# Adding the negated softmax maximum to the transposed scores by matmuls inside PSUM, in place of a DMA into an operand row

A Trainium2 kernel in raw Bass, reviewed for correctness before it was run.

## The reference

~~~python
import numpy as np
import jax
import jax.numpy as jnp
def _softmax(x, axis=-1):
    return jax.nn.softmax(x, axis=axis)
def _gelu(x):
    return jax.nn.gelu(x, approximate=True)
def _silu(x):
    return jax.nn.silu(x)
def _sigmoid(x):
    return jax.nn.sigmoid(x)
def _layernorm(x, axis=-1, eps=1e-05):
    m = jnp.mean(x, axis=axis, keepdims=True)
    v = jnp.var(x, axis=axis, keepdims=True)
    return (x - m) / jnp.sqrt(v + eps)
def _scatter_add(tgt, idx, src, axis=0):
    return tgt.at[idx].add(src)
def _segment_sum(src, seg, n):
    return jax.ops.segment_sum(src, seg, n)
kernel_name = 'mk_pixart_resid_d1_seqx_r8_6f2fb1'
def setup_inputs(seed: int=0):
    np.random.seed(seed)
    _w = jnp.asarray
    def _rec_inputs():
        import jax
        import jax.numpy as jnp
        _rk = jax.random.key(seed)
        x = -0.0002928 + 1 * jax.random.normal(jax.random.fold_in(_rk, 1), (16, 128, 256), jnp.float32)
        _lenS = 128 - jax.random.randint(jax.random.fold_in(_rk, 7), (16,), 0, max(1, 128 // 4) + 1, jnp.int32)
        _lenS2 = 128 - jax.random.randint(jax.random.fold_in(_rk, 8), (16,), 0, max(1, 128 // 4) + 1, jnp.int32)
        _ctx_2048P = jax.random.normal(jax.random.fold_in(_rk, 11), (16, 16, 256), jnp.float32)
        _ctx_2048c = jax.random.dirichlet(jax.random.fold_in(_rk, 511), 0.3 * jnp.ones((16,), jnp.float32), (16, 128))
        _ctx_2048t = jnp.einsum('bsk,bkd->bsd', _ctx_2048c, _ctx_2048P)
        _ctx_2048t = _ctx_2048t * jax.lax.rsqrt(jnp.mean(jnp.square(_ctx_2048t)) + 1e-12) * 0.953939
        ctx_2048 = -1.39393e-06 + 0.999914 * (_ctx_2048t + 0.3 * jax.random.normal(jax.random.fold_in(_rk, 611), (16, 128, 256), jnp.float32))
        itok_B_779_1933 = jax.random.randint(jax.random.fold_in(_rk, 12), (16,), 779, 1934, jnp.int32)
        return (x, ctx_2048, itok_B_779_1933)
    x, ctx_2048, itok_B_779_1933 = _rec_inputs()
    def _L0_xcond_setup():
        import jax, jax.numpy as jnp
        import numpy as np
        NUM_HEADS = 8
        HEAD_DIM = 64
        AVG_K_LENGTH = 20
        SCALE = 1.0 / (HEAD_DIM ** 0.5 * float(np.log(AVG_K_LENGTH)))
        key = jax.random.key(seed)
        k1, k2, k3, k4 = jax.random.split(key, 4)
        B, HD, LQ, LK = (4, NUM_HEADS * HEAD_DIM, 256, 256)
        q = jax.random.normal(k1, (B, HD, LQ), dtype=jnp.float32)
        k = jax.random.normal(k2, (B, HD, LK), dtype=jnp.float32)
        v = jax.random.normal(k3, (B, HD, LK), dtype=jnp.float32)
        k_length = jax.random.randint(k4, (B,), 64, LK + 1, dtype=jnp.int32)
        return {'q': q, 'k': k, 'v': v, 'k_length': k_length}
    _L0_xcond_all = _L0_xcond_setup()
    _L0_xcond_in = {k: v for k, v in _L0_xcond_all.items() if k in ()}
    del _L0_xcond_all
    def _L0_ffn_setup():
        import jax, jax.numpy as jnp
        import numpy as np
        E, K = (12, 3)
        B, S, H, I = (2, 256, 256, 640)
        def _forward(x, Wr, br, w1, b1, w2, b2, Wp1, bp1, Wp2, bp2):
            logits = jnp.einsum('bsh,he->bse', x, Wr) + br
            probs = jax.nn.softmax(logits, axis=-1)
            top_vals, top_idx = jax.lax.top_k(probs, K)
            ew = jax.nn.softmax(top_vals, axis=-1)
            out = jnp.zeros_like(x)
            for e in range(E):
                sel = top_idx == e
                mask = sel.any(axis=-1)
                cnt = sel.sum()
                w_e = jnp.sum(jnp.where(sel, ew, 0.0)) / jnp.maximum(cnt, 1).astype(ew.dtype)
                h = jax.nn.relu(jnp.einsum('bsh,hi->bsi', x, w1[e]) + b1[e])
                h = jnp.einsum('bsi,ih->bsh', h, w2[e]) + b2[e]
                out = out + mask[..., None].astype(x.dtype) * (w_e * h)
            pooled = out.mean(axis=1)
            phi = jax.nn.sigmoid(jax.nn.relu(pooled @ Wp1 + bp1) @ Wp2 + bp2)
            phi_mask = (phi > 0.7).astype(out.dtype)[:, :, None]
            return out * (1.0 - phi_mask * 0.8)
        key = jax.random.key(seed)
        ks = jax.random.split(key, 8)
        sH = np.float32(1.0 / np.sqrt(H))
        sI = np.float32(1.0 / np.sqrt(I))
        sH2 = np.float32(1.0 / np.sqrt(H // 2))
        return {'hidden_states': jax.random.normal(ks[0], (B, S, H), jnp.float32), 'Wr': jax.random.normal(ks[1], (H, E), jnp.float32) * sH, 'br': jnp.zeros((E,), jnp.float32), 'w1': jax.random.normal(ks[2], (E, H, I), jnp.float32) * sH, 'b1': jnp.zeros((E, I), jnp.float32), 'w2': jax.random.normal(ks[3], (E, I, H), jnp.float32) * sI, 'b2': jnp.zeros((E, H), jnp.float32), 'Wp1': jax.random.normal(ks[4], (H, H // 2), jnp.float32) * sH, 'bp1': jnp.zeros((H // 2,), jnp.float32), 'Wp2': jax.random.normal(ks[5], (H // 2, 1), jnp.float32) * sH2, 'bp2': jnp.zeros((1,), jnp.float32)}
    _L0_ffn_all = _L0_ffn_setup()
    _L0_ffn_in = {k: v for k, v in _L0_ffn_all.items() if k in ('Wr', 'br', 'w1', 'b1', 'w2', 'b2', 'Wp1', 'bp1', 'Wp2', 'bp2')}
    del _L0_ffn_all
    return {'x': x, 'ctx_2048': ctx_2048, 'itok_B_779_1933': itok_B_779_1933, 'L0_ffn_Wr': _L0_ffn_in['Wr'], 'L0_ffn_br': _L0_ffn_in['br'], 'L0_ffn_w1': _L0_ffn_in['w1'], 'L0_ffn_b1': _L0_ffn_in['b1'], 'L0_ffn_w2': _L0_ffn_in['w2'], 'L0_ffn_b2': _L0_ffn_in['b2'], 'L0_ffn_Wp1': _L0_ffn_in['Wp1'], 'L0_ffn_bp1': _L0_ffn_in['bp1'], 'L0_ffn_Wp2': _L0_ffn_in['Wp2'], 'L0_ffn_bp2': _L0_ffn_in['bp2']}
def reference(x, ctx_2048, itok_B_779_1933, L0_ffn_Wr, L0_ffn_br, L0_ffn_w1, L0_ffn_b1, L0_ffn_w2, L0_ffn_b2, L0_ffn_Wp1, L0_ffn_bp1, L0_ffn_Wp2, L0_ffn_bp2):
    import jax
    import jax.numpy as jnp
    def _L0_xcond_ref(q, k, v, k_length):
        import jax, jax.numpy as jnp
        import numpy as np
        NUM_HEADS = 8
        HEAD_DIM = 64
        AVG_K_LENGTH = 20
        SCALE = 1.0 / (HEAD_DIM ** 0.5 * float(np.log(AVG_K_LENGTH)))
        b, hd, lq = q.shape
        lk = k.shape[-1]
        d = hd // NUM_HEADS
        qh = q.reshape(b, NUM_HEADS, d, lq)
        kh = k.reshape(b, NUM_HEADS, d, lk)
        vh = v.reshape(b, NUM_HEADS, d, lk)
        s = SCALE * jnp.log(k_length.astype(jnp.float32))[:, None, None, None]
        attn = jnp.einsum('bhdq,bhdk->bhqk', qh, kh)
        attn = jax.nn.softmax(s * attn, axis=-1)
        out = jnp.einsum('bhqk,bhdk->bhdq', attn, vh)
        return out.reshape(b, hd, lq)
    def _L0_ffn_ref(hidden_states, Wr, br, w1, b1, w2, b2, Wp1, bp1, Wp2, bp2):
        import jax, jax.numpy as jnp
        import numpy as np
        E, K = (12, 3)
        B, S, H, I = (2, 256, 256, 640)
        def _forward(x, Wr, br, w1, b1, w2, b2, Wp1, bp1, Wp2, bp2):
            logits = jnp.einsum('bsh,he->bse', x, Wr) + br
            probs = jax.nn.softmax(logits, axis=-1)
            top_vals, top_idx = jax.lax.top_k(probs, K)
            ew = jax.nn.softmax(top_vals, axis=-1)
            out = jnp.zeros_like(x)
            for e in range(E):
                sel = top_idx == e
                mask = sel.any(axis=-1)
                cnt = sel.sum()
                w_e = jnp.sum(jnp.where(sel, ew, 0.0)) / jnp.maximum(cnt, 1).astype(ew.dtype)
                h = jax.nn.relu(jnp.einsum('bsh,hi->bsi', x, w1[e]) + b1[e])
                h = jnp.einsum('bsi,ih->bsh', h, w2[e]) + b2[e]
                out = out + mask[..., None].astype(x.dtype) * (w_e * h)
            pooled = out.mean(axis=1)
            phi = jax.nn.sigmoid(jax.nn.relu(pooled @ Wp1 + bp1) @ Wp2 + bp2)
            phi_mask = (phi > 0.7).astype(out.dtype)[:, :, None]
            return out * (1.0 - phi_mask * 0.8)
        return _forward(hidden_states, Wr, br, w1, b1, w2, b2, Wp1, bp1, Wp2, bp2)
    x = x + _L0_xcond_ref(_layernorm(x, axis=-1), ctx_2048, ctx_2048, itok_B_779_1933)
    x = x + _L0_ffn_ref(_layernorm(x, axis=-1), L0_ffn_Wr, L0_ffn_br, L0_ffn_w1, L0_ffn_b1, L0_ffn_w2, L0_ffn_b2, L0_ffn_Wp1, L0_ffn_bp1, L0_ffn_Wp2, L0_ffn_bp2)
    return x
_drawn_inputs = setup_inputs
def setup_inputs(seed=0):
    import zlib
    import numpy as np
    out = dict(_drawn_inputs(seed))
    spreads = {'L0_ffn_br': (0.0, 0.1),
     'L0_ffn_b1': (0.0, 0.272),
     'L0_ffn_b2': (0.0, 0.1),
     'L0_ffn_bp1': (0.0, 0.1)}
    factors = {}
    for name, (base, spread) in spreads.items():
        noise = np.random.default_rng([zlib.crc32(name.encode()), seed]).standard_normal(out[name].shape)
        drawn = base * np.exp(spread * noise) if base else spread * noise
        out[name] = jnp.asarray(drawn.astype(out[name].dtype))
    for name, factor in factors.items():
        out[name] = (out[name] * factor).astype(out[name].dtype)
    return out
~~~

## The kernel before

This version passed the check below.

Parts that the change does not touch are left out, as marked.

~~~python
import math
import concourse.bass as bass
from concourse import mybir
from contextlib import ExitStack
F32 = mybir.dt.float32
F16 = mybir.dt.float16
I32 = mybir.dt.int32
U16 = mybir.dt.uint16
ALU = mybir.AluOpType
ACT = mybir.ActivationFunctionType
AX = mybir.AxisListType
B, S, D = 16, 128, 256
HEADS, HD = 8, 16
PAIRS = HEADS // 2
E, TOPK, I = 12, 3, 640
KC, IC = D // 128, I // 128
EPS = 1e-5
SCALE = 1.0 / (64 ** 0.5 * math.log(20))
WS = 64.0
LEAD = 3
HALF = 128
SLOTS = 2 * HALF
TILES = B * S * TOPK // SLOTS + E - 1
CH = B * TOPK
def build(nc, x, ctx_in, klen, Wr, br, w1, b1, w2, b2, Wp1, bp1, Wp2, bp2, out):
    st = ExitStack()
    with st:
        def sb(name, shape, dt):
            return st.enter_context(nc.sbuf_tensor(name, shape, dt))
        def sem(name):
            return st.enter_context(nc.semaphore(name))
        parts_dram = nc.dram_tensor("qk_parts", (B, 2, 128, 4, D), F16, kind="Internal").ap()
        acc_dram = [nc.dram_tensor(f"acc{p}", (B * S + HALF, D), F32, kind="Internal").ap() for p in range(2)]
        xn2_dram = nc.dram_tensor("xn2", (B * S + 128, 2, D), F16, kind="Internal").ap()
# ... lines 35 to 46 left out
        idx_all = sb("idx_all", [128, B, TOPK], F32)
        mask = sb("mask", [128, B, E], F16)
        seen = sb("seen", [128, B + 1, E], F16)
        iota_e = sb("iota_e", [128, E], F32)
        def view(t, dt, first, shape, letters):
# ... lines 52 to 62 left out
            return part.rearrange(f"p ({names}) -> p {names}", **dict(zip(letters[1:], shape[1:])))
        qkop = sb("qkop", [128, 2, 2, 2, PAIRS, D], F16)
        qop, kop = qkop[:, 0], qkop[:, 1]
        prob = sb("prob", [128, 2, PAIRS, KC, D], F32)
        mixed = sb("mixed", [128, 2 * KC * PAIRS * 64 + 2 * D], F32)
        vst = view(mixed, F32, 0, (2, KC, PAIRS, 2, 32), "rcjgd")
        qkf = view(mixed, F32, 2 * KC * PAIRS * 64, (2, D), "xf")
        ones32 = sb("ones32", [128, 2, 32], F32)
        wstage = sb("wstage", [128, 2, KC * I], F32)
        parts = sb("parts", [128, 4, D], F16)
        ctx_k = sb("ctx_k", [128, 2, D], F32)
        ctx_v = sb("ctx_v", [128, 2, D], F32)
        att = sb("att", [128, D], F32)
        xn2 = sb("xn2s", [128, D], F32)
        xn2T = sb("xn2T", [128, KC, 128], F32)
        xn2hl = sb("xn2hl", [128, 2, D], F16)
        negm = sb("negm", [128, 2, PAIRS, 2], F16)
        negmT = sb("negmT", [8, 2, 128], F16)
        wr_s = sb("wr_s", [128, KC, E], F32)
        br_s = sb("br_s", [128, E], F32)
        klen_i = sb("klen_i", [128, B], I32)
        klen_f = sb("klen_f", [128, B], F32)
        lnk = sb("lnk", [128, B], F32)
        bn1 = sb("bn1", [128, 6], F32)
        mv1 = sb("mv1", [128, 2, 2], F32)
        rs1 = sb("rs1", [128, 2], F32)
        bn2 = sb("bn2", [128, 6], F32)
        mv2 = sb("mv2", [128, 2, 2], F32)
        rs2 = sb("rs2", [128, 2], F32)
        vpe = sb("vpe", [128, 2], F32)
# ... lines 93 to 106 left out
        sidx = [sb(f"sidx{p}", [128, 2], I32) for p in range(2)]
        at_slot = view(prob, F16, 0, (CH, HALF), "ks")
        tile_cmp = view(prob, F32, CH * HALF // 2, (TILES + 1, E), "te")
        at_tile = view(wstage, F16, 0, (CH, 2 * TILES), "kt")
        oh_val = view(wstage, F32, CH * TILES, (B, TOPK, E), "bce")
        lexp = view(parts, F32, 0, (B, E), "be")
        iota_s = view(parts, F16, 2 * 2 * B * E, (HALF,), "s")
        prefix = view(parts, F32, B * E, (B, E), "be")
        small = view(ctx_v, F32, 0, (10, CH), "nk")
# ... lines 116 to 118 left out
        y = view(prob, F32, 4 * D + 2 * KC * SLOTS, (2, 2, D), "rvf")
        hid_hi = view(wstage, F16, 0, (2, IC, SLOTS), "ris")
        hid_lo = view(mixed, F16, 0, (2, IC, SLOTS), "ris")
        sum_w = view(xn2, F32, 0, (128,), "k")
        mean_w = view(xn2, F32, 128, (2 * B - 1,), "k")
        pooledT = view(xn2, F32, 160, (KC, B), "kb")
        z1T = view(xn2, F32, 192, (B,), "b")
        factor = view(xn2, F32, 208, (B,), "b")
        pooled_s = view(xn2T, F32, 0, (D,), "f")
        acc_s = [view(t, F32, 0, (B, D), "bd") for t in (prob, qkop)]
        wp1_s = view(parts, F32, 0, (KC, 128), "kj")
        b1s = att[0:E * IC, 0:128]
        zeros = hid[:].rearrange("p i s -> p (i s)")[:, 0:D]
        bank = [st.enter_context(nc.psum_tensor(f"bank{i}", [128, 512], F32)) for i in range(8)]
        sq = bank[0:2]
        sk = bank[2:4]
        av = bank[4:6]
        misc_a, misc_b = bank[6], bank[7]
        negm_ps = misc_a[:, 0:64].bitcast(F16)
        passed = sem("passed")
        pool_const, dve_const = sem("pool_const"), sem("dve_const")
        klen_loaded, tables_loaded = sem("klen_loaded"), sem("tables_loaded")
        exp_warm = sem("exp_warm")
        x_first, x_rest = sem("x_first"), sem("x_rest")
        klen_float, lnk_ready = sem("klen_float"), sem("lnk_ready")
        ctxk_loaded = [sem("ctxk_even"), sem("ctxk_odd")]
        ctxv_loaded = [sem("ctxv_even"), sem("ctxv_odd")]
        bn1_ready, mv1_ready = sem("bn1_ready"), sem("mv1_ready")
        ve1_ready, rs1_ready = sem("ve1_ready"), sem("rs1_ready")
        qkf_ready, hi_ready, lo_ready = sem("qkf_ready"), sem("hi_ready"), sem("lo_ready")
        parts_stored = sem("parts_stored")
        qk_loaded = [[sem(f"qk_loaded{p}{g}") for g in range(2)] for p in range(2)]
        sq_ready, max_ready = sem("sq_ready"), sem("max_ready")
        negm_turned, negm_copied = sem("negm_turned"), sem("negm_copied")
        negm_loaded = [sem("negm_loaded0"), sem("negm_loaded1")]
        v_turned, v_ready = sem("v_turned"), sem("v_ready")
        sk_ready, prob_ready = sem("sk_ready"), sem("prob_ready")
        av_ready, rden_ready, att_ready = sem("av_ready"), sem("rden_ready"), sem("att_ready")
        x1_ready = sem("x1_ready")
        bn2_ready, mv2_ready = sem("bn2_ready"), sem("mv2_ready")
        ve2_ready, rs2_ready, xn2_ready = sem("ve2_ready"), sem("rs2_ready"), sem("xn2_ready")
        hi2_ready, lo2_ready, xn2_stored = sem("hi2_ready"), sem("lo2_ready"), sem("xn2_stored")
        xn2_turned, xn2T_ready = sem("xn2_turned"), sem("xn2T_ready")
        lg_summed, lg_ready, top_ready = sem("lg_summed"), sem("lg_ready"), sem("top_ready")
        idx_ready, idxf_ready, oh_ready = sem("idx_ready"), sem("idxf_ready"), sem("oh_ready")
        kept_ready = sem("kept_ready")
        mask_ready, seen_ready = sem("mask_ready"), sem("seen_ready")
# ... lines 166 to 208 left out
        STEPS = ["triangle", "cnt", "full", "tiles", "tri_tiles", "end", "base", "prefix", "oh_val", "pos", "pos_i",
# ... lines 210 to 224 left out
        LAST = 2
        ROUTE_AT = [(), (), (), (), (0,), (1,), (2,), (3, 4, 5, 6)]
        BY_POOL = (0,)
# ... lines 228 to 234 left out
        BY_ACT = 6
        QB = B // 4
# ... lines 237 to 249 left out
        def _(sp):
# ... lines 251 to 259 left out
            def store_parts(b):
                wait_alone(sp, lo_ready, b + 1)
                sp.dma_start(parts_dram[b, 0].rearrange("p (r t) f -> p r (t f)", r=2),
                             parts[:, 0:2].rearrange("p t f -> p (t f)").unsqueeze(1).to_broadcast([128, 2, 2 * D])
                             ).then_inc(parts_stored, 16)
                sp.dma_start(parts_dram[b, 1, :, 0:2, :], parts[:, 2:4, :]).then_inc(parts_stored, 16)
                sp.dma_start(parts_dram[b, 1, :, 2:4, :], parts[:, 3:1:-1, :]).then_inc(parts_stored, 16)
            def load_ctx_k(b, par):
                wait_alone(sp, qkf_ready, 2 * b - 2)
                sp.dma_start(ctx_k[:, par, :], ctx_in[b]).then_inc(ctxk_loaded[par], 16)
            def load_qk(b, par, g):
                wait_alone(sp, parts_stored, 48 * b + 48)
                wait_alone(sp, sk_ready, 8 * (b - 2) + 4 * g + 4)
                for i, dst in ((0, qop), (1, kop)):
                    src = parts_dram[b, i].rearrange("(j g d) t f -> g (d t) j f", g=2, d=HD)[g]
                    sp.dma_start(dst[0:64, par, g], src).then_inc(qk_loaded[par][g], 16)
            def load_negm(b, par, g):
                wait_alone(sp, negm_copied, 2 * b + g + 1)
                sp.dma_start(qop[64:65, par, g].rearrange("o j (c q) -> o (j c) q", c=2),
                             negmT[0:8, g, :]).then_inc(negm_loaded[g], 16)
            def weights(b, i):
                wait_alone(sp, wlo_ready[i], 2 * b)
                src = (w1, w2)[i][bass.ds(b, 1)].rearrange("o (c p) i -> p (o c) i", p=128)
                sp.dma_start(wstage[:, i, :].rearrange("p (c i) -> p c i", c=(KC, IC)[i]), src).then_inc(w_loaded[i], 16)
            def iteration(b, par):
                if has(b + LEAD + 1):
                    load_ctx_k(b + LEAD + 1, par)
                if has(b + 2):
                    wait_alone(sp, v_turned, b + 1)
                    sp.dma_start(ctx_v[:, par, :], ctx_in[b + 2]).then_inc(ctxv_loaded[par], 16)
                if has(b):
                    load_negm(b, par, 1)
                if has(b + 1, 1, E):
                    weights(b + 1, 0)
                if has(b + 2):
                    load_qk(b + 2, par, 0)
                if has(b - 2):
                    wait_alone(sp, hi2_ready, b - 1)
                    wait_alone(sp, lo2_ready, b - 1)
                    sp.dma_start(xn2_dram[bass.ds((b - 2) * S, S)], xn2hl[:]).then_inc(xn2_stored, 16)
                if has(b + LEAD):
                    store_parts(b + LEAD)
                if has(b + 1):
                    load_negm(b + 1, 1 - par, 0)
                if has(b + 1, 1, E):
                    weights(b + 1, 1)
                if has(b + 2):
                    load_qk(b + 2, par, 1)
                if has(b, 0, B + 1):
                    for a in acc_dram:
                        sp.dma_start(a[bass.ds(b * HALF, HALF)], zeros).then_inc(zeros_stored, 16)
                if isinstance(b, int) and b == E:
                    sp.dma_start(xn2_dram[B * S:B * S + HALF].rearrange("p h f -> p (h f)"),
                                 zeros.bitcast(F16)).then_inc(pads_stored, 16)
                    sp.dma_start(pred[:, 0:1], bp1.rearrange("(p o) -> p o", o=1)).then_inc(pred_loaded, 16)
                    sp.dma_start(pred[:, 1:2], Wp2).then_inc(pred_loaded, 16)
                    sp.dma_start(pred[:, 2:3], bp2.partition_broadcast(128)).then_inc(pred_loaded, 16)
            store_parts(0)
            for g in range(2):
                load_qk(0, 0, g)
            sp.wait_ge(zeros_set, 2)
            load_ctx_k(2, 0)
            store_parts(1)
            load_ctx_k(3, 1)
            for g in range(2):
                load_qk(1, 1, g)
            load_negm(0, 0, 0)
            weights(0, 0)
            weights(0, 1)
            store_parts(2)
            batches(sp, iteration)
            sp.wait_ge(x1_ready, B)
            sp.dma_start(b1s, b1.rearrange("e (c i) -> (e c) i", i=128)).then_inc(b1_loaded, 16)
            sp.wait_ge(sk_ready, HEADS * B)
            sp.dma_start(b2w.rearrange("p e d -> p (e d)"),
                         b2.rearrange("e d -> (e d)").partition_broadcast(128)).then_inc(b2_loaded, 16)
            sp.wait_ge(table_made, made("b2w"))
            sp.dma_start(wp1_s, Wp1.rearrange("(c p) j -> p c j", p=128)).then_inc(pred_loaded, 16)
            load_sums(sp, 0)
            for q in range(0, 4, 2):
                store_out(sp, q)
            sp.wait_ge(out_stored, 16 * 4)
        @block.gpsimd
        def _(pool):
            g = nc.gpsimd
            g.memset(neghalf[:], -0.5).then_inc(pool_const, 1)
            g.memset(eps_s[:], EPS).then_inc(pool_const, 1)
            for m, start in ((ident, 0.0), (ident16, 0.0), (upper16, 1.0)):
                g.memset(m[:], start).then_inc(pool_const, 1)
            g.memset(ones16[:], 1.0).then_inc(pool_const, 1)
            pool.wait_ge(pool_const, 6)
            g.memset(qop[64:128].bitcast(F32), 0.0).then_inc(pool_const, 1)
            pool.wait_ge(pool_const, 7)
            for m in (ident, ident16):
                g.affine_select(out=m[:], in_=m[:], compare_op=ALU.not_equal, fill=1.0, base=0,
                                pattern=[[-1, 128]], channel_multiplier=1).then_inc(pool_const, 1)
            g.affine_select(out=upper16[:], in_=upper16[:], compare_op=ALU.is_gt, fill=0.0, base=0,
                            pattern=[[1, 128]], channel_multiplier=-1).then_inc(pool_const, 1)
            g.iota(iota_e[:], pattern=[[1, E]], base=0, channel_multiplier=0,
                   allow_small_or_imprecise_dtypes=True).then_inc(pool_const, 1)
            g.iota(row_of[:], pattern=[[0, 1]], base=0, channel_multiplier=1,
                   allow_small_or_imprecise_dtypes=True).then_inc(pool_const, 1)
            g.memset(zeros, 0.0).then_inc(zeros_set, 1)
            g.memset(zero_i[:], 0).then_inc(zeros_set, 1)
            def rstd(mv, rs, b, par, mv_ready, ve_ready, rs_ready, k):
# ... lines 365 to 406 left out
            g.iota(iota_s, pattern=[[1, HALF]], base=0, channel_multiplier=0,
                   allow_small_or_imprecise_dtypes=True).then_inc(iotas_set, 1)
            g.iota(small[:, 9, :].rearrange("p (b c) -> p b c", c=TOPK), pattern=[[S, B], [0, TOPK]], base=-B * S,
                   channel_multiplier=1, allow_small_or_imprecise_dtypes=True).then_inc(iotas_set, 1)
            pool.wait_ge(lo2_ready, B)
            pool.wait_ge(xn2_turned, B)
# ... lines 413 to 419 left out
            def gather(t, par):
# ... lines 421 to 424 left out
                for h in range(2):
                    g.indirect_dma_start(out=xg[:, par, h].rearrange("p h f -> p (h f)"), out_offset=None,
                                         in_=xn2_dram.rearrange("r h f -> r (h f)"),
                                         in_offset=bass.IndirectOffsetOnAxis(ap=gidx[par][:, h:h + 1], axis=0),
                                         bounds_check=B * S + HALF - 1, oob_is_err=False).then_inc(gathered[par], 16)
            def scatter(t, par):
                for h in range(2):
# ... lines 432 to 434 left out
                for h in range(2):
                    wait_alone(pool, y_ready, 2 * t + h + 1)
                    g.indirect_dma_start(out=acc_dram[h],
                                         out_offset=bass.IndirectOffsetOnAxis(ap=sidx[par][:, h:h + 1], axis=0),
                                         in_=y[:, par, h, :], in_offset=None, bounds_check=B * S + HALF - 1,
                                         oob_is_err=False, compute_op=ALU.add).then_inc(scattered[h], 16)
            pool.wait_ge(table_made, made("idx_tab"))
            pool.wait_ge(xn2_stored, 16 * B)
# ... lines 443 to 456 left out
        @block.scalar
        def _(act):
            a = nc.scalar
            act.wait_ge(klen_float, 1)
            a.activation(lnk[:], klen_f[:], ACT.Ln).then_inc(lnk_ready, 1)
            act.wait_ge(pool_const, 2)
            a.activation(rs2[:, 0:1], eps_s[:], ACT.Exp).then_inc(exp_warm, 1)
            def high(b):
                act.wait_ge(qkf_ready, 2 * b + 2)
                wait_some(act, parts_stored, 48 * b)
                a.activation(parts[:, 0:3:2, :], qkf[:], ACT.Copy).then_inc(hi_ready, 1)
            def copy_negm(b, g):
                act.wait_ge(negm_turned, 2 * b + g + 1)
                wait_some(act, negm_loaded[g], 16 * b)
                a.activation(negmT[:, g, :], negm_ps[0:8, :], ACT.Copy).then_inc(negm_copied, 1)
            def copy_v(b, par):
                act.wait_ge(v_turned, b + 1)
                wait_some(act, av_ready, 2 * (b - 2) + 2)
                src = misc_a[:, 0:KC * 128].rearrange("p (c j g d) -> p c j g d", c=KC, g=2, d=HD)
                for g in range(2):
                    a.activation(vst[:, par, :, :, g, HD * g:HD * g + HD], src[:, :, :, g, :],
                                 ACT.Copy).then_inc(v_ready, 1)
            def exps(b, par, s):
                g, j = divmod(s, PAIRS)
                act.wait_ge(sk_ready, 8 * b + s + 1)
                if j == 0:
                    wait_some(act, av_ready, 2 * b + g - 1)
                a.activation(prob[:, g, j], sk[s % 2][:].rearrange("p (c q) -> p c q", c=KC),
                             ACT.Exp).then_inc(prob_ready, 1)
            def weight_hi(b, i, h):
# ... lines 487 to 489 left out
                if i in BY_POOL:
                    if h == 0:
                        a.activation(wstage[:, i], wstage[:, i], ACT.Copy, scale=WS).then_inc(wscaled, 1)
                        act.wait_ge(wscaled, len(BY_POOL) * b + len(BY_POOL[:i]) + 1)
                    a.activation(hi, src, ACT.Copy).then_inc(whi_ready, 1)
                else:
                    a.activation(hi, src, ACT.Copy, scale=WS).then_inc(whi_ready, 1)
            def iteration(b, par):
                for s in range(HEADS):
                    if has(b):
                        exps(b, par, s)
                    if s == 2 and has(b - 2):
                        act.wait_ge(xn2_turned, b - 1)
                        a.activation(xn2T[:], misc_b[:, 0:256].rearrange("p (c t) -> p c t", c=KC),
                                     ACT.Copy).then_inc(xn2T_ready, 1)
                        wait_some(act, xn2_stored, 16 * (b - 2))
                        a.activation(xn2hl[:, 0, :], xn2[:], ACT.Copy).then_inc(hi2_ready, 1)
                    if s == 1 and has(b):
                        copy_negm(b, 1)
# ... lines 509 to 518 left out
            high(1)
            act.wait_ge(dve_const, 1)
            copy_v(0, 0)
            copy_negm(0, 0)
            high(2)
            batches(act, iteration)
            act.wait_ge(b1_turned, 1)
            a.activation(b1T[:].rearrange("p e c -> p (e c)"), misc_b[:, 0:E * IC], ACT.Copy).then_inc(b1T_ready, 1)
            act.wait_ge(table_made, made("l_sub"))
            a.activation(lexp, lexp, ACT.Exp).then_inc(exp_made, 1)
# ... lines 529 to 536 left out
            def tile(t, par):
# ... lines 538 to 540 left out
                for c in range(IC):
# ... lines 542 to 546 left out
                    if c in (2, 4):
                        first = 0 if c == 2 else 3
                        wait_alone(act, hid_ready, IC * t + c + 1)
                        if c == 2:
                            wait_some(act, y_summed, 2 * t - 2)
                        a.activation(hid_hi[:, par, first:c + 1, :], hid[:, first:c + 1, :], ACT.Copy).then_inc(hid_hi_ready, 1)
            act.wait_ge(table_made, made("exp_tab"))
            tiles(act, tile)
# ... lines 555 to 562 left out
            for b in range(B - BY_ACT, B):
                a.activation(acc_s[0][:, b, :], acc_s[0][:, b, :], ACT.Copy, scale=factor[:, b:b + 1]).then_inc(acc_scaled, 1)
            for q in range(1, 4, 2):
                store_out(act, q)
        @block.vector
        def _(dve):
# ... lines 569 to 585 left out
            def maximum(b, s):
# ... lines 587 to 590 left out
                v.tensor_reduce(negm[:, g, j], sq[s % 2][:].rearrange("p (c k) -> p c k", c=2), AX.X, ALU.max,
                                negate=True).then_inc(max_ready, 1)
            def weight_lo(b, i, h):
                dve.wait_ge(whi_ready, 4 * b + 2 * i + h + 1)
# ... lines 595 to 630 left out
            def iteration(b, par):
                for s in range(HEADS):
# ... lines 633 to 640 left out
                    if s == 1 and has(b + LEAD):
                        operands(b + LEAD, 1 - par)
                    if s == 3 and has(b + LEAD + 1):
                        stats(b + LEAD + 1, par, bn1, mv1, bn1_ready, mv1_ready)
                    if s == 4 and has(b - 1):
                        dve.wait_ge(av_ready, 2 * b)
                        wait_some(dve, x1_ready, b - 1)
                    if s in (4, 5) and has(b - 1):
                        q = slice(0, D // 2) if s == 4 else slice(D // 2, D)
                        v.reciprocal(att[:, q], av[1 - par][:, D:2 * D][:, q]).then_inc(rden_ready, 1)
                    if s == 5 and has(b - 1):
                        dve.wait_ge(rden_ready, 2 * b)
                        v.tensor_tensor(att[:], av[1 - par][:, 0:D], att[:], ALU.mult).then_inc(att_ready, 1)
                    if s in (6, 7) and has(b, 0, E):
                        weight_lo(b, 1, (6, 7).index(s))
                    if s == 7 and has(b - 1):
                        dve.wait_ge(x1_ready, b)
                        stats(b - 1, 1 - par, bn2, mv2, bn2_ready, mv2_ready)
# ... lines 659 to 663 left out
            stats(1, 1, bn1, mv1, bn1_ready, mv1_ready)
            dve.wait_ge(lnk_ready, 1)
            dve.wait_ge(exp_warm, 1)
            operands(0, 0)
            operands(1, 1)
            v.memset(vst[:], 0.0).then_inc(dve_const, 1)
            v.memset(ones32[:], 0.0).then_inc(dve_const, 1)
            v.memset(seen[:, 0, :], 0.0).then_inc(dve_const, 1)
            v.memset(kop[64:128].bitcast(F32), 0.0).then_inc(dve_const, 1)
            dve.wait_ge(dve_const, 4)
            v.memset(ones32[:, 0, 0:HD], 1.0).then_inc(dve_const, 1)
            v.memset(ones32[:, 1, HD:2 * HD], 1.0).then_inc(dve_const, 1)
            v.memset(kop[64:65], 1.0).then_inc(dve_const, 1)
            dve.wait_ge(x_rest, 16)
            stats(2, 0, bn1, mv1, bn1_ready, mv1_ready)
            stats(3, 1, bn1, mv1, bn1_ready, mv1_ready)
            for s in range(HEADS):
                maximum(0, s)
            operands(2, 0)
            batches(dve, iteration)
            def turned_rows(t, par):
                dve.wait_ge(xg_turned, t + 1)
                wait_some(dve, h_summed, IC * (t - 1))
                v.tensor_copy(xT[:, par].rearrange("p k s -> p (k s)"), bank[5][:].bitcast(F16)).then_inc(xT_ready, 1)
            done = [0]
            def step(name, op):
# ... lines 690 to 707 left out
            dve.wait_ge(av_ready, 2 * B)
            tt("triangle", tri, iota_e[:].unsqueeze(2).to_broadcast([128, E, E]),
               iota_e[:].unsqueeze(1).to_broadcast([128, E, E]), ALU.is_ge)
            dve.wait_ge(counted, 1)
# ... lines 712 to 753 left out
            T = misc_b[:, 64:64 + 2 * TILES]
# ... lines 755 to 833 left out
            dve.wait_ge(pooled_turned, 1)
            v.tensor_copy(pooledT.rearrange("p k b -> p (k b)"), bank[1][:, 0:KC * B]).then_inc(pooledT_ready, 1)
            dve.wait_ge(phi_exp, 1)
            v.tensor_scalar(factor, factor, 1.0, None, ALU.add).then_inc(factor_ready, 1)
# ... lines 838 to 850 left out
        def _(pe):
            t = nc.tensor
            def scores_q(b, par, s):
                g, j = divmod(s, PAIRS)
                if j == 0:
                    pe.wait_ge(qk_loaded[par][g], per_parity(b, par, 32))
                wait_some(pe, max_ready, 8 * b + s - 1)
                for c in range(2):
                    mm = t.matmul(sq[s % 2][:, c * D:(c + 1) * D], qop[0:64, par, g, j, c * 128:(c + 1) * 128],
                                  kop[0:64, par, g, j, :], start=True, stop=True)
                mm.then_inc(sq_ready, 1)
            def scores_k(b, par, s):
                g, j = divmod(s, PAIRS)
                if j == 0:
                    pe.wait_ge(negm_loaded[g], 16 * b + 16)
                wait_some(pe, prob_ready, 8 * b + s - 1)
                for c in range(KC):
                    mm = t.matmul(sk[s % 2][:, c * D:(c + 1) * D], kop[:, par, g, j, c * 128:(c + 1) * 128],
                                  qop[:, par, g, j, :], start=True, stop=True)
                mm.then_inc(sk_ready, 1)
            def sums(b, par, g, quarter):
                c, what = divmod(quarter, 2)
                if quarter == 0:
                    pe.wait_ge(prob_ready, 8 * b + 4 * g + 4)
                    if g == 0:
                        pe.wait_ge(v_ready, 2 * b + 2)
                        wait_some(pe, att_ready, b - 1)
                for j in range(PAIRS):
                    lhs = vst[:, par, c, j, g, :] if what == 0 else ones32[:, g, :]
                    mm = t.matmul(av[par][32 * j:32 * j + 32, what * D:(what + 1) * D], lhs, prob[:, g, j, c, :],
                                  start=(g == 0 and quarter == 0), stop=(g == 1 and c == 1),
                                  skip_group_check=True)
                if quarter == 3:
                    mm.then_inc(av_ready, 1)
            def turn_negm(b, g):
                pe.wait_ge(max_ready, 8 * b + 4 * g + 4)
                if g == 1 or (isinstance(b, int) and b == 0):
                    pe.wait_ge(v_ready, 2 * b + 2)
                else:
                    pe.wait_ge(negm_copied, 2 * b)
                t.transpose(negm_ps[0:8, :], negm[:, g].rearrange("p j c -> p (j c)"),
                            ident16[:]).then_inc(negm_turned, 1)
            def turn_v(b, par):
                pe.wait_ge(ctxv_loaded[par], per_parity(b, par, 16))
                if not (isinstance(b, int) and b == 0):
                    pe.wait_ge(negm_copied, 2 * b + 1)
                for c in range(KC):
                    mm = t.transpose(misc_a[:, c * 128:(c + 1) * 128], ctx_v[:, par, c * 128:(c + 1) * 128], ident[:])
                mm.then_inc(v_turned, 1)
            def turn_xn2(b):
                pe.wait_ge(xn2_ready, b + 1)
                wait_some(pe, lg_ready, b)
                for c in range(KC):
                    mm = t.transpose(misc_b[:, c * 128:(c + 1) * 128], xn2[:, c * 128:(c + 1) * 128], ident[:])
                mm.then_inc(xn2_turned, 1)
            def router(b):
                pe.wait_ge(xn2T_ready, b + 1)
                for c in range(KC):
                    mm = t.matmul(misc_b[:, 0:E], xn2T[:, c, :], wr_s[:, c, :], start=(c == 0), stop=(c == KC - 1))
                mm.then_inc(lg_summed, 1)
            def iteration(b, par):
                for s in range(HEADS):
# ... lines 913 to 916 left out
                    for quarter in ((0,), (1,), (2, 3), ())[s % 4]:
                        if s < 4 and has(b - 1):
                            sums(b - 1, 1 - par, 1, quarter)
                        if s >= 4 and has(b):
                            sums(b, par, 0, quarter)
                    if s == 0 and has(b):
                        turn_negm(b, 1)
                    if s == 3 and has(b - 2):
                        router(b - 2)
                    if s == 4 and has(b + 1):
                        turn_negm(b + 1, 0)
                    if s == 6 and has(b + 1):
                        turn_v(b + 1, 1 - par)
                    if s == 1 and has(b - 2):
                        turn_xn2(b - 2)
            pe.wait_ge(pool_const, 11)
            turn_v(0, 0)
            for s in range(HEADS):
                scores_q(0, 0, s)
            turn_negm(0, 0)
            pe.wait_ge(dve_const, 7)
            pe.wait_ge(tables_loaded, 32)
            batches(pe, iteration)
            pe.wait_ge(seen_ready, B)
            pe.wait_ge(negm_copied, 2 * B)
            pe.wait_ge(v_ready, 2 * B)
            pe.wait_ge(lg_ready, B)
            flat = "p b e -> p (b e)"
            t.matmul(misc_a[:, 0:B * E], upper16[:], mask[:].rearrange(flat), start=True, stop=False)
            t.matmul(misc_a[:, 0:B * E], ones16[:], seen[:, 0:B].rearrange(flat), start=False, stop=True)
            t.matmul(misc_a[:, B * E:B * E + E], ones16[:], seen[:, B, :], start=True, stop=True).then_inc(counted, 1)
            pe.wait_ge(b1_loaded, 16)
            t.transpose(misc_b[:, 0:E * IC], b1s, ident[0:E * IC, 0:E * IC]).then_inc(b1_turned, 1)
            pe.wait_ge(tile_marked, 1)
            pe.wait_ge(b1T_ready, 1)
            for k in range(CH):
                if k % (CH // 2) == 0:
                    pe.wait_ge(table_made, made("at_slot_1") + k // (CH // 2))
                mm = t.matmul(misc_b[:, 64:64 + 2 * TILES], at_slot[:, k, :], at_tile[:, k, :], start=(k == 0),
                              stop=(k == CH - 1))
            mm.then_inc(table_summed, 1)
            def turn_rows(n, par):
                pe.wait_ge(gathered[par], (n - par) * 16 + 32)
                if isinstance(n, int) and n < 2:
                    wait_some(pe, xT_ready, n)
                for k in range(2 * KC):
                    for h in range(2):
                        at = k * SLOTS + h * HALF
                        mm = t.transpose(bank[5][:].bitcast(F16)[:, at:at + HALF],
                                         xg[:, par, h, k // KC, (k % KC) * 128:(k % KC) * 128 + 128], ident16[:])
                mm.then_inc(xg_turned, 1)
            def hidden(n, par):
                e = pe.value_load(exp_tab[0:1, bass.ds(n, 1)], min_val=0, max_val=E - 1)
                if isinstance(n, int) and n == 0:
                    pe.wait_ge(xT_ready, 1)
                wait_some(pe, hid_ready, IC * n)
                for c in range(IC):
                    dst = bank[c][:, 0:SLOTS]
                    terms = [(wp, xp, k) for k in range(KC) for wp, xp in ((0, 0), (0, 1), (1, 0))]
                    for i, (wp, xp, k) in enumerate(terms):
                        mm = t.matmul(dst, w1s[:, bass.ds(e, 1), wp, k, c * 128:(c + 1) * 128].squeeze(1),
                                      xT[:, par, xp * KC + k, :], start=(i == 0), stop=(i == len(terms) - 1))
                    mm.then_inc(h_summed, 1)
                return e
            def outputs(n, par, e=None):
# ... lines 982 to 985 left out
                for c in range(IC):
                    w = w2s[:, bass.ds(e, 1), c].squeeze(1)
                    for h in range(2):
# ... lines 989 to 993 left out
                        if c == IC - 1:
                            mm.then_inc(y_summed, 1)
            turn_rows(0, 0)
            pe.wait_ge(table_made, made("w_part"))
            t.matmul(misc_b[:, 256:256 + E], sum_w, small[:, 7, 0:E], start=True, stop=True).then_inc(weight_summed, 1)
            turn_rows(1, 1)
            hidden(0, 0)
# ... lines 1001 to 1013 left out
            for b in range(B):
                if b % QB == 0:
                    pe.wait_ge(acc_summed[b // QB], 1)
                mm = t.matmul(bank[0][0:B, 0:D], mean_w[:, B - 1 - b:2 * B - 1 - b], acc_s[0][:, b, :],
                              start=(b == 0), stop=(b == B - 1))
            mm.then_inc(pooled, 1)
            pe.wait_ge(pooled_copied, 1)
            for k in range(KC):
                mm = t.transpose(bank[1][:, k * B:(k + 1) * B], pooled_s[0:B, k * 128:(k + 1) * 128], ident[0:B, 0:B])
            mm.then_inc(pooled_turned, 1)
            pe.wait_ge(pooledT_ready, 1)
            pe.wait_ge(pred_loaded, 64)
            for k in range(KC):
                mm = t.matmul(bank[1][:, 64:64 + B], wp1_s[:, k, :], pooledT[:, k, :], start=(k == 0), stop=(k == KC - 1))
            mm.then_inc(z1_summed, 1)
            pe.wait_ge(z1_ready, 1)
            t.matmul(bank[1][:, 96:96 + B], pred[:, 1:2].to_broadcast([128, 128]), z1T, start=True,
                     stop=True).then_inc(phi_summed, 1)
_INS = ["x", "ctx_2048", "itok_B_779_1933", "L0_ffn_Wr", "L0_ffn_br", "L0_ffn_w1", "L0_ffn_b1", "L0_ffn_w2",
        "L0_ffn_b2", "L0_ffn_Wp1", "L0_ffn_bp1", "L0_ffn_Wp2", "L0_ffn_bp2"]
def kernel(**inputs):
# ... lines 1035 to 1039 left out
    for name in _INS:
        a = np.ascontiguousarray(inputs[name])
        arrays[name] = a
        args.append(nc.dram_tensor(name, a.shape, mybir.dt.from_np(a.dtype), kind="ExternalInput").ap())
    out = nc.dram_tensor("out", (B, S, D), F32, kind="ExternalOutput")
# ... lines 1045 to 1048 left out
~~~

## The change

The softmax shift used to reach the key-major scores through an extra operand row: a DMA copied the transposed negated maxima into `qop[64:65]`, and a row of ones in `kop[64:65]` added them. This version removes that DMA from the path between the maxima and the scores. `negmT` becomes a zero-padded 128-row operand, and short matmuls with a broadcast identity column as stationary operand add the right row to each half of the score bank. The score matmuls in `scores_k` then have no wait of their own for the maxima, because there only the shift waits for `negm_copied`.

~~~diff
--- before.py
+++ after.py
@@ -76,9 +76,9 @@
         xn2 = sb("xn2s", [128, D], F32)
         xn2T = sb("xn2T", [128, KC, 128], F32)
         xn2hl = sb("xn2hl", [128, 2, D], F16)
         negm = sb("negm", [128, 2, PAIRS, 2], F16)
-        negmT = sb("negmT", [8, 2, 128], F16)
+        negmT = sb("negmT", [128, 2, 128], F16)
         wr_s = sb("wr_s", [128, KC, E], F32)
         br_s = sb("br_s", [128, E], F32)
         klen_i = sb("klen_i", [128, B], I32)
         klen_f = sb("klen_f", [128, B], F32)
@@ -149,9 +149,8 @@
         parts_stored = sem("parts_stored")
         qk_loaded = [[sem(f"qk_loaded{p}{g}") for g in range(2)] for p in range(2)]
         sq_ready, max_ready = sem("sq_ready"), sem("max_ready")
         negm_turned, negm_copied = sem("negm_turned"), sem("negm_copied")
-        negm_loaded = [sem("negm_loaded0"), sem("negm_loaded1")]
         v_turned, v_ready = sem("v_turned"), sem("v_ready")
         sk_ready, prob_ready = sem("sk_ready"), sem("prob_ready")
         av_ready, rden_ready, att_ready = sem("av_ready"), sem("rden_ready"), sem("att_ready")
         x1_ready = sem("x1_ready")
@@ -272,12 +271,8 @@
                 wait_alone(sp, sk_ready, 8 * (b - 2) + 4 * g + 4)
                 for i, dst in ((0, qop), (1, kop)):
                     src = parts_dram[b, i].rearrange("(j g d) t f -> g (d t) j f", g=2, d=HD)[g]
                     sp.dma_start(dst[0:64, par, g], src).then_inc(qk_loaded[par][g], 16)
-            def load_negm(b, par, g):
-                wait_alone(sp, negm_copied, 2 * b + g + 1)
-                sp.dma_start(qop[64:65, par, g].rearrange("o j (c q) -> o (j c) q", c=2),
-                             negmT[0:8, g, :]).then_inc(negm_loaded[g], 16)
             def weights(b, i):
                 wait_alone(sp, wlo_ready[i], 2 * b)
                 src = (w1, w2)[i][bass.ds(b, 1)].rearrange("o (c p) i -> p (o c) i", p=128)
                 sp.dma_start(wstage[:, i, :].rearrange("p (c i) -> p c i", c=(KC, IC)[i]), src).then_inc(w_loaded[i], 16)
@@ -286,10 +281,8 @@
                     load_ctx_k(b + LEAD + 1, par)
                 if has(b + 2):
                     wait_alone(sp, v_turned, b + 1)
                     sp.dma_start(ctx_v[:, par, :], ctx_in[b + 2]).then_inc(ctxv_loaded[par], 16)
-                if has(b):
-                    load_negm(b, par, 1)
                 if has(b + 1, 1, E):
                     weights(b + 1, 0)
                 if has(b + 2):
                     load_qk(b + 2, par, 0)
@@ -298,10 +291,8 @@
                     wait_alone(sp, lo2_ready, b - 1)
                     sp.dma_start(xn2_dram[bass.ds((b - 2) * S, S)], xn2hl[:]).then_inc(xn2_stored, 16)
                 if has(b + LEAD):
                     store_parts(b + LEAD)
-                if has(b + 1):
-                    load_negm(b + 1, 1 - par, 0)
                 if has(b + 1, 1, E):
                     weights(b + 1, 1)
                 if has(b + 2):
                     load_qk(b + 2, par, 1)
@@ -322,9 +313,8 @@
             store_parts(1)
             load_ctx_k(3, 1)
             for g in range(2):
                 load_qk(1, 1, g)
-            load_negm(0, 0, 0)
             weights(0, 0)
             weights(0, 1)
             store_parts(2)
             batches(sp, iteration)
@@ -346,11 +336,12 @@
             g.memset(eps_s[:], EPS).then_inc(pool_const, 1)
             for m, start in ((ident, 0.0), (ident16, 0.0), (upper16, 1.0)):
                 g.memset(m[:], start).then_inc(pool_const, 1)
             g.memset(ones16[:], 1.0).then_inc(pool_const, 1)
-            pool.wait_ge(pool_const, 6)
+            g.memset(negmT[:].bitcast(F32), 0.0).then_inc(pool_const, 1)
+            pool.wait_ge(pool_const, 7)
             g.memset(qop[64:128].bitcast(F32), 0.0).then_inc(pool_const, 1)
-            pool.wait_ge(pool_const, 7)
+            pool.wait_ge(pool_const, 8)
             for m in (ident, ident16):
                 g.affine_select(out=m[:], in_=m[:], compare_op=ALU.not_equal, fill=1.0, base=0,
                                 pattern=[[-1, 128]], channel_multiplier=1).then_inc(pool_const, 1)
             g.affine_select(out=upper16[:], in_=upper16[:], compare_op=ALU.is_gt, fill=0.0, base=0,
@@ -465,11 +456,13 @@
                 act.wait_ge(qkf_ready, 2 * b + 2)
                 wait_some(act, parts_stored, 48 * b)
                 a.activation(parts[:, 0:3:2, :], qkf[:], ACT.Copy).then_inc(hi_ready, 1)
             def copy_negm(b, g):
+                if isinstance(b, int) and b == 0:
+                    act.wait_ge(pool_const, 7)
                 act.wait_ge(negm_turned, 2 * b + g + 1)
-                wait_some(act, negm_loaded[g], 16 * b)
-                a.activation(negmT[:, g, :], negm_ps[0:8, :], ACT.Copy).then_inc(negm_copied, 1)
+                wait_some(act, sk_ready, 8 * (b - 1) + 4 * g + 4)
+                a.activation(negmT[0:8, g, :], negm_ps[0:8, :], ACT.Copy).then_inc(negm_copied, 1)
             def copy_v(b, par):
                 act.wait_ge(v_turned, b + 1)
                 wait_some(act, av_ready, 2 * (b - 2) + 2)
                 src = misc_a[:, 0:KC * 128].rearrange("p (c j g d) -> p c j g d", c=KC, g=2, d=HD)
@@ -672,9 +665,8 @@
             v.memset(kop[64:128].bitcast(F32), 0.0).then_inc(dve_const, 1)
             dve.wait_ge(dve_const, 4)
             v.memset(ones32[:, 0, 0:HD], 1.0).then_inc(dve_const, 1)
             v.memset(ones32[:, 1, HD:2 * HD], 1.0).then_inc(dve_const, 1)
-            v.memset(kop[64:65], 1.0).then_inc(dve_const, 1)
             dve.wait_ge(x_rest, 16)
             stats(2, 0, bn1, mv1, bn1_ready, mv1_ready)
             stats(3, 1, bn1, mv1, bn1_ready, mv1_ready)
             for s in range(HEADS):
@@ -860,14 +852,20 @@
                                   kop[0:64, par, g, j, :], start=True, stop=True)
                 mm.then_inc(sq_ready, 1)
             def scores_k(b, par, s):
                 g, j = divmod(s, PAIRS)
-                if j == 0:
-                    pe.wait_ge(negm_loaded[g], 16 * b + 16)
                 wait_some(pe, prob_ready, 8 * b + s - 1)
                 for c in range(KC):
-                    mm = t.matmul(sk[s % 2][:, c * D:(c + 1) * D], kop[:, par, g, j, c * 128:(c + 1) * 128],
-                                  qop[:, par, g, j, :], start=True, stop=True)
+                    t.matmul(sk[s % 2][:, c * D:(c + 1) * D], kop[0:128, par, g, j, c * 128:(c + 1) * 128],
+                             qop[0:128, par, g, j, :], start=True, stop=False, skip_group_check=True)
+                if j == 0:
+                    pe.wait_ge(negm_copied, 2 * b + g + 1)
+                for u in range(2):
+                    pick = ident16[0:128, 2 * j + u:2 * j + u + 1].to_broadcast([128, 128])
+                    for c in range(KC):
+                        at = c * D + u * 128
+                        mm = t.matmul(sk[s % 2][:, at:at + 128], pick, negmT[0:128, g, :], start=False,
+                                      stop=True, skip_group_check=True)
                 mm.then_inc(sk_ready, 1)
             def sums(b, par, g, quarter):
                 c, what = divmod(quarter, 2)
                 if quarter == 0:
@@ -928,14 +926,14 @@
                     if s == 6 and has(b + 1):
                         turn_v(b + 1, 1 - par)
                     if s == 1 and has(b - 2):
                         turn_xn2(b - 2)
-            pe.wait_ge(pool_const, 11)
+            pe.wait_ge(pool_const, 12)
             turn_v(0, 0)
             for s in range(HEADS):
                 scores_q(0, 0, s)
             turn_negm(0, 0)
-            pe.wait_ge(dve_const, 7)
+            pe.wait_ge(dve_const, 6)
             pe.wait_ge(tables_loaded, 32)
             batches(pe, iteration)
             pe.wait_ge(seen_ready, B)
             pe.wait_ge(negm_copied, 2 * B)
~~~

## The check

The check is the build for the chip, then a run in the instruction-level simulator with its race detector on. The run must end, and the outputs must be finite and agree with the reference within bounds. The ways it can end:

A. it passes
B. a data race: two accesses to the same memory (SBUF, PSUM or DRAM) that nothing orders, a PSUM bank conflict among them
C. a semaphore race: a wait that different increments can meet, or an increment or clear that is not ordered with a wait and can change what the wait sees
D. deadlock or hang: instructions wait on each other for ever, whether the build finds the cycle, the simulator stops, or the run times out
E. NaN or inf turns up in an output or on the way
F. wrong values: finite, but they differ from the reference by more than the check allows
G. a read of memory that was never written or still holds another tile's data, or an access out of bounds
H. the build refuses the kernel: no space, an operand or instruction that the hardware rules do not allow, or a check of the builder such as low-precision accumulation
I. the chip stops the program with an error

## The review, before the run

**Row selection and layout.** `negm[q, g, j, c]` is transposed, so row `2*j + c` of `negmT[:, g]` holds the negated maxima of query half `c`. `pick` is column `2*j + u` of `ident16`, broadcast over 128 stationary columns. The product puts row `2*j+u` on every output partition, at columns `c*D + u*128`. This is the right value in the right place. Both operands are F16, and a broadcast stationary operand is already used for `pred[:, 1:2]`.

**Zero padding.** Pool clears `negmT`, and ACT overwrites rows 0 to 7 after `act.wait_ge(pool_const, 7)`. The increments are neghalf, eps, three masks, ones16 and negmT, which makes 7. The `qop` memset cannot raise the count earlier because Pool itself waits for 7. PE's wait moves from 11 to 12 and still covers `iota_e`. Rows 64 to 127 of `qop` and `kop` are zero, so contracting over 128 rows adds nothing.

**`dve_const`.** One memset went away and the total falls from 7 to 6. PE now waits for 6. Safe in the code shown.

**Reuse of `negmT`.** `copy_negm(b, g)` waits for `sk_ready` at `8*(b-1)+4*g+4`, which is the last reader of that group one batch earlier. The increment sits on the last shift matmul, so it covers the earlier matmuls as well.

**Read after write on `negmT`.** `pe.wait_ge(negm_copied, 2*b+g+1)` stands before the shift matmuls of `j == 0`. The copies run in the order (b,0), (b,1), (b+1,0), so the count is exact.

**Deadlock.** `scores_k(b,4)` needs `copy_negm(b,1)`, which ACT issues at s = 1. Beyond the work ahead of it in ACT's queue, that copy waits, after batch 0, only for `turn_negm(b,1)` from s = 0 and the previous batch's `sk_ready`. No cycle is visible.

**`qop`/`kop` loads.** `load_qk` still waits on `sk_ready`, and `scores_q` still takes the `qk_loaded` wait on PE before `scores_k`.

**Accumulation in `sk[s % 2]`: least trusted.** One bank of 512 fp32 columns holds both key chunks. The order of writes is:

1. c = 0, `start=True`, columns 0–255. The bank's bits are cleared, then set on 0–255.
2. c = 1, `start=True`, columns 256–511. The bits of the whole bank are cleared again, then set on 256–511 only.
3. Shift matmuls with `start=False` at 0, 256, 128 and 384.

The Trainium skill's page "PSUM — Partial Sum Buffer" says that a first-matmul flag clears the written bits of the whole 2 KiB bank in the quadrants written, and that a later matmul without it overwrites where the bit is clear. After step 2, columns 0–255 hold scores but have clear bits. The shifts at 0 and 128 therefore replace the scores with −max. Those at 256 and 384 add correctly.

The kernel itself shows that the simulator applies this rule. In `sums`, only `g == 0 and quarter == 0` has `start`. Columns `D:2D` of `av` rely on that bank-wide clear to discard the data of two batches earlier, and that version passed. The old score code was immune because every matmul there was a complete group. `skip_group_check=True` now lets the two overlapping groups through.

**Effect.** For keys 0–127, `prob` becomes exp(−max) instead of exp(s−max), as if each of those scores were zero. Numerator and denominator use the same wrong weights, so everything stays finite. The logit scale is about 0.3 and the dot products have a spread of about 4, so true weights vary by factors of several. The attention output moves by roughly a tenth of x's scale, and some tokens' top-3 experts change too. That is well beyond rounding.

The repair is to give `start=True` only to c = 0. The c = 1 matmul would then overwrite its own clear columns, and all four shifts would accumulate.

Chances: A 4%, B 2%, C 1%, D 1%, E 1%, F 87%, G 1%, H 2%, I 1%.

Forecast: F

## The result

The version gave wrong values.

~~~text
output 0 (16, 128, 256): relative error 1.596e-01 (under 2e-2 is asked for); farthest at (14, 50, 248): -0.45748090744018555 for -3.290344715118408
~~~

## The repair

A later version passed the same check. Against the failing version:

~~~diff
--- before.py
+++ after.py
@@ -850,19 +850,19 @@
                 for c in range(2):
                     mm = t.matmul(sq[s % 2][:, c * D:(c + 1) * D], qop[0:64, par, g, j, c * 128:(c + 1) * 128],
                                   kop[0:64, par, g, j, :], start=True, stop=True)
                 mm.then_inc(sq_ready, 1)
             def scores_k(b, par, s):
                 g, j = divmod(s, PAIRS)
                 wait_some(pe, prob_ready, 8 * b + s - 1)
                 for c in range(KC):
                     t.matmul(sk[s % 2][:, c * D:(c + 1) * D], kop[0:128, par, g, j, c * 128:(c + 1) * 128],
-                             qop[0:128, par, g, j, :], start=True, stop=False, skip_group_check=True)
+                             qop[0:128, par, g, j, :], start=(c == 0), stop=False, skip_group_check=True)
                 if j == 0:
                     pe.wait_ge(negm_copied, 2 * b + g + 1)
                 for u in range(2):
                     pick = ident16[0:128, 2 * j + u:2 * j + u + 1].to_broadcast([128, 128])
                     for c in range(KC):
                         at = c * D + u * 128
                         mm = t.matmul(sk[s % 2][:, at:at + 128], pick, negmT[0:128, g, :], start=False,
                                       stop=True, skip_group_check=True)
                 mm.then_inc(sk_ready, 1)
~~~

## Why

**The fault.** In `scores_k` both score matmuls open an accumulation group in the same PSUM bank, and both carry `start=True`:

`qop[0:128, par, g, j, :], start=True, stop=False, skip_group_check=True)`

The bank `sk[s % 2]` is `[128, 512]` in F32, one whole 2 KiB bank. Chunk c = 0 fills columns 0 to 255 and chunk c = 1 fills columns 256 to 511. A start flag clears the written bits of the whole bank in the quadrants written, and leaves the data alone.

The events for one `s` run as follows:

1. c = 0: all bits cleared, scores written to 0–255, those bits set.
2. c = 1: all bits cleared again, scores written to 256–511, only those bits set. Columns 0–255 hold correct scores under clear bits.
3. u = 0: the shift at column 0 finds clear bits and overwrites. The shift at 256 finds set bits and adds.
4. u = 1: the shift at 128 overwrites, and the shift at 384 adds.

Columns 0–255, which are keys 0–127 for all 256 queries, therefore hold −max alone. Columns 256–511 hold score − max as intended. ACT then computes `ACT.Exp` of both halves.

Half the keys get the weight exp(−max), the weight of a score of zero. The reciprocal of the denominator is built from the same `prob`, so the weights still sum to one and everything stays finite. The attention output is wrong, it feeds the residual, the second layer norm and the router, and the check reports a relative error of 1.596e-01.

**Why the earlier version passed.** There each matmul was a complete group with `start=True, stop=True`. The second start also cleared the bits over 0–255, but nothing accumulated there afterwards. The −max came in through row 64 of the operands. The change made later matmuls depend on bits that the second start destroys. `skip_group_check=True` in the new code suggests that the group check was switched off here; no run shows what that check would have said.

**The repair.** The one altered expression is `start=(c == 0)`. The first matmul clears the bank's written bits and writes 0–255. The second has no start, finds its own columns clear, and overwrites them while setting their bits. All 512 columns then have set bits, and all four shifts add. This cures the arithmetic rather than silencing the check, since the sums in the bank become score − max everywhere. The same version with only this line altered passed.

The rest of the change stays in the passing version and has no part in the fault: the 128-row zeroed `negmT`, the broadcast `pick`, the waits on `negm_copied` and `sk_ready`, the new counts for `pool_const` and `dve_const`, and the removal of `load_negm`.

**Not settled.** The message gives one total error. It does not divide it between the attention output itself and expert choices altered by it, nor say why (14, 50, 248) is the farthest element.

## On a chip

Yes, it would do harm on a chip. The Trainium skill's page "PSUM — Partial Sum Buffer" reports, as measured on trn2, that a second start in the same bank and quadrant clears the first group's bits, so that group's next matmul overwrites its partial sum and no error is raised. The version itself was run only in the simulator.

## The review in hindsight

The review named the cause, the letter and the repair that was later made. The deciding step was to write out the state of the written bits over the 512 columns after each matmul of one `s`, instead of asking whether the two chunks overlap in columns. They do not, and that makes the pair look harmless.

The second good step was evidence from the kernel that the simulator follows the bank-wide rule. In `sums`, columns `D:2D` never get a start of their own, yet the earlier version passed.

Some claims go further than the evidence. No run shows that `skip_group_check=True` is what let the two groups through. Another is that "some tokens' top-3 experts change too". The large miss at (14, 50, 248) would fit it, but no run shows it. The estimate that the attention output moves by "roughly a tenth of x's scale" is likewise unmeasured. The forecast did need some estimate of size, because the attention output is added to x. The reported error is about eight times the 2e-2 bound, and the run does not say how much of it either effect accounts for.

## What to carry to other kernels

When a matmul that used to be a complete group becomes the first of several that accumulate, list every other start flag and every transpose in the same PSUM bank and quadrants between that matmul and its last addend. Disjoint columns do not protect a group, because a start clears the written bits of the whole 2 KiB bank in the quadrants it writes. With several disjoint column ranges in one bank, the pattern of the repair is one start, on the first matmul issued in that bank and quadrant. Check that it covers every quadrant the other ranges write (`sums` needs one start per quadrant), and that the first matmul of each other range finds clear bits and so overwrites. Where `skip_group_check=True` appears, track the bits by hand.
